# A change to a kernel

A Trainium2 kernel in Tile for eight cores. Each change is traced through the code before it is run; then its result is given, and at the end why.

## The inputs

From the reference program:

~~~python
kernel_name = 'mk_cond_resid_d1_seqx_r4_d7d879'
_drawn_inputs = setup_float32
def setup_float32(seed: int=0):
    np.random.seed(seed)
    _w = jnp.asarray
    def _rec_inputs():
        import jax
        import jax.numpy as jnp
        _rk = jax.random.key(0)
        x = -0.0005207 + 1.001 * jax.random.normal(jax.random.fold_in(_rk, 1), (16, 256, 256), jnp.float32)
        _lenS = 256 - jax.random.randint(jax.random.fold_in(_rk, 7), (16,), 0, max(1, 256 // 4) + 1, jnp.int32)
        _lenS2 = 256 - jax.random.randint(jax.random.fold_in(_rk, 8), (16,), 0, max(1, 256 // 4) + 1, jnp.int32)
        fside_Bx8_0 = jax.random.uniform(jax.random.fold_in(_rk, 11), (16, 8), jnp.float32, 0.0, 0.556406)
        condB_sharedgateprob = jax.random.uniform(jax.random.fold_in(_rk, 12), (16,), jnp.float32, 0.0, 0.794948)
        return (x, fside_Bx8_0, condB_sharedgateprob)
    x, fside_Bx8_0, condB_sharedgateprob = _rec_inputs()
    def _L0_cond_setup():
        import jax, jax.numpy as jnp
        import numpy as np
        E, B, S, D, F = (8, 2, 256, 256, 1024)
        key = jax.random.key(0)
        ks = jax.random.split(key, 9)
        sc_d = 1.0 / np.sqrt(D)
        sc_f = 1.0 / np.sqrt(F)
        hidden_states = jax.random.normal(ks[0], (B, S, D), dtype=jnp.float32)
        gating_probs = jax.nn.softmax(jax.random.normal(ks[1], (B, E), dtype=jnp.float32), axis=-1)
        shared_gate_prob = jax.nn.sigmoid(jax.random.normal(ks[2], (B, 1), dtype=jnp.float32))
        Wg = jax.random.normal(ks[3], (E, D, F), dtype=jnp.float32) * sc_d
        Wu = jax.random.normal(ks[4], (E, D, F), dtype=jnp.float32) * sc_d
        Wd = jax.random.normal(ks[5], (E, F, D), dtype=jnp.float32) * sc_f
        Sg = jax.random.normal(ks[6], (D, F), dtype=jnp.float32) * sc_d
        Su = jax.random.normal(ks[7], (D, F), dtype=jnp.float32) * sc_d
        Sd = jax.random.normal(ks[8], (F, D), dtype=jnp.float32) * sc_f
        return {'hidden_states': hidden_states, 'gating_probs': gating_probs, 'shared_gate_prob': shared_gate_prob, 'Wg': Wg, 'Wu': Wu, 'Wd': Wd, 'Sg': Sg, 'Su': Su, 'Sd': Sd}
    _L0_cond_all = _L0_cond_setup()
    _L0_cond_in = {k: v for k, v in _L0_cond_all.items() if k in ('Wg', 'Wu', 'Wd', 'Sg', 'Su', 'Sd')}
    del _L0_cond_all
    return {'x': x, 'fside_Bx8_0': fside_Bx8_0, 'condB_sharedgateprob': condB_sharedgateprob, 'L0_cond_Wg': _L0_cond_in['Wg'], 'L0_cond_Wu': _L0_cond_in['Wu'], 'L0_cond_Wd': _L0_cond_in['Wd'], 'L0_cond_Sg': _L0_cond_in['Sg'], 'L0_cond_Su': _L0_cond_in['Su'], 'L0_cond_Sd': _L0_cond_in['Sd']}
def setup_float32(seed=0):
    import zlib
    import numpy as np
    out = dict(_drawn_inputs(seed))
    spreads = {}
    factors = {}
    for name, (base, spread) in spreads.items():
        noise = np.random.default_rng([zlib.crc32(name.encode()), seed]).standard_normal(out[name].shape)
        drawn = base * np.exp(spread * noise) if base else spread * noise
        out[name] = jnp.asarray(drawn.astype(out[name].dtype))
    for name, factor in factors.items():
        out[name] = (out[name] * factor).astype(out[name].dtype)
    return out
def setup_inputs():
    return {k: jnp.asarray(v).astype(jnp.bfloat16) for k, v in setup_float32(0).items()}
~~~

## The kernel

This version passes the check below.

~~~python
from contextlib import ExitStack
from concourse import mybir, masks
from concourse.libnrt import PhysicalAddress, logical_to_physical_core_id
from concourse.kernels.custom_comms.operand import get_peer_info
BF = mybir.dt.bfloat16
F32 = mybir.dt.float32
ACT = mybir.ActivationFunctionType
ALU = mybir.AluOpType
ENG = mybir.EngineType
E, F, D = 9, 1024, 256
GROUPS = [list(range(8))]
QUARTERS = [slice(d, d + 64) for d in (0, 128, 64, 192)]
LAG = (5, 6)
TOKENS = (256, 192, 64)
H_SUMS = [[(9, 0, 2, 1), (10, 4, 5, 1)], [(11, 5, 7, 1), (12, 6, 8, 1)], [(13, 2, 6, 1), (14, 7, 8, 1)], [(15, 0, 1, -1),
          (16, 3, 4, -1)], [(17, 1, 10, 1)], [(18, 3, 9, 1)], [(19, 10, 9, 1)], [(20, 16, 12, -1)], [(21, 12, 5,
          -1)], [(22, 14, 2, -1)], [(23, 14, 15, 1)]]
W_SUMS = [[(6, 2, 3, -1), (7, 4, 5, -1)], [(8, 0, 4, 1), (9, 2, 5, 1)], [(10, 2, 4, 1), (11, 3, 5, 1)], [(12, 1, 6, 1)],
          [(13, 0, 7, 1)], [(14, 0, 12, -1)], [(15, 13, 1, -1)], [(16, 1, 3, -1)]]
PRODUCTS = [(17, 1), (11, 5), (18, 6), (19, 12), (20, 2), (21, 9), (13, 7), (5, 11), (12, 10), (22, 13), (23, 0), (9, 14),
            (2, 15), (10, 16), (14, 8)]
C_SUMS = [[15, 1, 9, 1], [16, 5, 15, 1], [17, 3, 13, -1], [18, 6, 16, 1], [19, 4, 14, -1], [20, 11, 17, 1], [21, 18, 20,
          1], [22, 19, 21, 1], [23, 12, 2, -1], [24, 16, 17, 1], [25, 19, 23, 1], [26, 24, 25, 1], [27, 8, 10,
          1], [28, 21, 27, -1], [29, 0, 1, 1], [30, 7, 13, 1], [31, 29, 30, -1], [32, 8, 14, 1], [33, 32, 18,
          -1], [34, 7, 12, -1], [35, 14, 15, -1], [36, 34, 35, 1]]
C_OUT = [(22, 1), (26, 1), (28, 1), (31, 1), (33, 1), (36, 1)]
POOL_GROUPS = (0, 1, 2, 3, 4, 5, 7, 9, 11)
LAG3 = 7
TAIL = 24
LEAD = 1
def input_shard_spec():
    s = ("core_a", "core_b", "hbm")
    return {"x": (s, None, None), "fside_Bx8_0": (s, None), "condB_sharedgateprob": (s,)}
def gather_to_rank0(tc, cc, pieces, waits):
    for arm in tc.SwitchCoreId([ENG.Pool, ENG.SP]):
        node = arm.pa.node_id
        base = arm.logical - arm.logical % 8
        r = arm.logical - base
        pa0 = PhysicalAddress.from_phys(logical_to_physical_core_id(base, node), node_id=node)
        if r:
            peer = get_peer_info(arm.pa, pa0)
            for sem, _, parts, _ in pieces:
                for src, dst in parts:
                    cc.remote_dma(dst(r), src, remote_sem=sem, local_sem=sem, pid=pa0.pnc,
                                  routing_id=pa0.rid, dma_engine_mask=peer.peer_dma_mask)
            for sem, _, parts, _ in pieces:
                cc.wait_inc(sem, bin(peer.peer_dma_mask).count("1") * len(parts),
                            acquire_for_writing=[src for src, _ in parts], block_collective=True)
        else:
            total = 0
            for k in range(1, 8):
                pk = PhysicalAddress.from_phys(logical_to_physical_core_id(base + k, node), node_id=node)
                total += bin(get_peer_info(pk, pa0).peer_dma_mask).count("1")
            for k, piece in enumerate(pieces):
                piece[3](True)
                if k == 0:
                    cc.wait_entry_barrier(synchronizes=[p[1] for p in pieces])
                for sem, sent in waits:
                    if sent[-1] is piece:
                        cc.wait_inc(sem, total * sum(len(p[2]) for p in sent), acquire=[p[1] for p in sent])
                        for p in sent:
                            p[3](False)
def kernel(tc, ins, outs):
    nc = tc.nc
    out = outs[0].rearrange("b s d -> (b s) d").rearrange("(r n) d -> n r d", r=8)
    xrows = ins["x"].rearrange("b s d -> (b s) d")
    x = ins["x"].rearrange("b s d -> (b s) d").rearrange("(q p) d -> p q d", p=128)
    Wg, Wu, Wd = ins["L0_cond_Wg"], ins["L0_cond_Wu"], ins["L0_cond_Wd"]
    Sg, Su, Sd = ins["L0_cond_Sg"], ins["L0_cond_Su"], ins["L0_cond_Sd"]
    with ExitStack() as ctx:
        const = ctx.enter_context(tc.sbuf_pool(name="const", bufs=1))
        work = ctx.enter_context(tc.sbuf_pool(name="work", bufs=3))
        pairs = ctx.enter_context(tc.sbuf_pool(name="pairs", bufs=3))
        keep = ctx.enter_context(tc.sbuf_pool(name="keep", bufs=1))
        pg = ctx.enter_context(tc.psum_pool(name="pg", bufs=3))
        pu = ctx.enter_context(tc.psum_pool(name="pu", bufs=3))
        pacc = ctx.enter_context(tc.psum_pool(name="pacc", bufs=2))
        xs = const.tile([128, 2, D], BF, name="xs")
        wg = [const.tile([128, 2, F], BF, name=f"wg{e}") for e in range(E)]
        wu = [const.tile([128, 2, F], BF, name=f"wu{e}") for e in range(E)]
        wdall = const.tile([128, 8 * E, D], BF, name="wdall")
        wd = [wdall[:, e * 8:(e + 1) * 8] for e in range(E)]
        gsrc = [(Wg[e] if e < 8 else Sg).rearrange("(c p) f -> p c f", p=128) for e in range(E)]
        usrc = [(Wu[e] if e < 8 else Su).rearrange("(c p) f -> p c f", p=128) for e in range(E)]
        dsrc = [(Wd[e] if e < 8 else Sd).rearrange("(c p) f -> p c f", p=128) for e in range(E)]
        gp = const.tile([128, 2, 8], BF, name="gp")
        sg = const.tile([128, 2], BF, name="sg")
        ident = const.tile([128, 128], BF, name="ident")
        warm = const.tile([128, 128], BF, name="warm")
        xq0 = const.tile([128, D], BF, name="xq0")
        xq1 = const.tile([128, 128], BF, name="xq1")
        every = [const.tile([128, 7, 2, D], BF, name=f"every{p}") for p in range(2)]
        every_q = [const.tile([32, 7, D], BF, name=f"every_q{i}") for i in range(2)]
        arrivals = (*every_q[::-1], *every[::-1])
        def load_gu(e, lo, hi):
            f = slice(lo * 128, hi * 128)
            nc.sync.dma_start(out=wg[e][:, :, f], in_=gsrc[e][:, :, f])
            nc.sync.dma_start(out=wu[e][:, :, f], in_=usrc[e][:, :, f])
        def load_d(e, lo, hi):
            nc.sync.dma_start(out=wd[e][:, lo:hi], in_=dsrc[e][:, lo:hi])
        xT = const.tile([128, 2, 2, 128], BF, name="xT")
        xT2 = const.tile([128, 2, 256], BF, name="xT2")
        with tc.manual_schedule(engines={ENG.SP, ENG.Pool, ENG.Activation}):
            nc.gpsimd.dma_start(out=gp[:].rearrange("p b e -> p (b e)"),
                                in_=ins["fside_Bx8_0"].rearrange("b e -> (b e)").partition_broadcast(128))
            nc.gpsimd.dma_start(out=sg[:], in_=ins["condB_sharedgateprob"][:].partition_broadcast(128))
            masks.make_identity(nc, ident[:])
            nc.sync.dma_start(out=xs[:, 0], in_=x[:, 0])
            load_gu(0, 0, 2)
            nc.sync.dma_start_transpose(out=xT[:, 1], in_=xrows[128:256])
            nc.vector.memset(warm[:], 0.0)
            nc.vector.memset(xq0[96:128], 0.0)
            nc.scalar.activation(out=wg[0][:, 0, 256:257], in_=warm[:, 0:1], func=ACT.Silu)
            nc.scalar.dma_start(out=wg[0][:, :, 256:512], in_=gsrc[0][:, :, 256:512])
            nc.scalar.dma_start(out=wu[0][:, :, 256:512], in_=usrc[0][:, :, 256:512])
            load_gu(0, 4, 6)
            load_gu(0, 6, 8)
            load_gu(1, 0, 2)
            load_d(0, 0, 4)
            load_gu(1, 2, 4)
            load_gu(1, 4, 6)
            load_d(0, 4, 8)
            load_gu(1, 6, 8)
            for e in range(2, 4):
                for c in range(0, 8, 4):
                    load_gu(e, c, c + 4)
                    load_d(e - 1, c, c + 4)
            for e in range(4, E + 1):
                for c in range(0, 8, 4 if e == 8 else 8):
                    if e < E:
                        load_gu(e, c, c + (4 if e == 8 else 8))
                for c in range(0, 8, 4):
                    load_d(e - 1, c, c + 4)
                if e == 6:
                    for q in range(2):
                        nc.sync.dma_start_transpose(out=xT2[:, :, q * 128:q * 128 + 128],
                                                    in_=xrows[256 + q * 128:384 + q * 128])
                    for q in range(1, 2):
                        nc.sync.dma_start(out=xs[:, q], in_=x[:, q])
                    nc.sync.dma_start(out=xq0[64:96], in_=xrows[448:480])
                    for dh in range(2):
                        nc.sync.dma_start(out=xq1[64 + dh * 32:96 + dh * 32],
                                          in_=xrows[480:512, dh * 128:(dh + 1) * 128])
        coef = const.tile([128, 2, E], F32, name="coef")
        om = const.tile([128, 2], F32, name="om")
        hsum, wsum, hpair, hsum3, wsum3 = {}, {}, {}, {}, {}
        NH, NW, PRE = len([op for ins in H_SUMS for op in ins]), len([op for ins in W_SUMS for op in ins]), 3
        sm = const.tile([128, 960], F32, name="sm")
        sm7 = sm[:, 0:896].rearrange("p (i t) -> p i t", t=128)
        sm15 = sm[:].rearrange("p (i t) -> p i t", t=64)
        r = [const.tile([128, 128], F32, name=f"r{i}") for i in range(4)]
        def sum_weights(w, v, eng):
            eng.tensor_add(out=w[:, :, 0:2], in0=v[:, :, :, 0:128], in1=v[:, :, :, 128:256])
            eng.tensor_sub(out=w[:, :, 2:4].rearrange("p i a d -> p i (a d)"), in0=v[:, :, 0], in1=v[:, :, 1])
            eng.tensor_add(out=w[:, :, 4], in0=v[:, :, 0, 0:128], in1=v[:, :, 1, 128:256])
        def sum_weights_half(n):
            if n % 2 == 0:
                wsum[-1] = pairs.tile([128, NW * 256], BF, name="wsum", bufs=2)
            w = wsum[-1][:, n % 2 * 1280:n % 2 * 1280 + 1280].rearrange("p (i k d) -> p i k d", i=2, k=5)
            e, c = divmod(n % 18 * 4, 8)
            sum_weights(w, wd[e][:, c:c + 4].rearrange("p (i j) d -> p i j d", j=2),
                        nc.vector)
            wsum[n] = w
        def sum_hidden_half(n):
            t = pairs.tile([128, 15 * 128], BF, name="hsum", bufs=3)[:, 0:1280].rearrange("p (i k d) -> p i k d", i=2, k=5)
            h, m = hpair[n], TOKENS[n // 18] // 2
            nc.vector.tensor_add(out=t[:, :, 0:2, 0:m], in0=h[:, :, 0].rearrange("p i (a d) -> p i a d", a=2),
                                 in1=h[:, :, 1].rearrange("p i (a d) -> p i a d", a=2))
            nc.vector.tensor_sub(out=t[:, :, 2:4, 0:m], in0=h[:, :, :, m:2 * m], in1=h[:, :, :, 0:m])
            nc.vector.tensor_add(out=t[:, :, 4, 0:m], in0=h[:, :, 0, 0:m], in1=h[:, :, 1, m:2 * m])
            hsum[n] = t
        def emit_sum(eng, ins, block, slot, base):
            def term(i):
                idx = [op[i] for op in ins]
                if len(idx) == 1:
                    return block(slice(idx[0], idx[0] + 1)) if idx[0] < base else slot(slice(idx[0] - base, idx[0] - base + 1))
                return block(slice(idx[0], idx[1] + 1, idx[1] - idx[0]))
            lo = ins[0][0] - base
            f = eng.tensor_add if ins[0][3] > 0 else eng.tensor_sub
            f(out=slot(slice(lo, lo + len(ins))), in0=term(1), in1=term(2))
        def weight_steps(g):
            if g == 3:
                w = keep.tile([128, 8 * E * TOKENS[2]], BF, name="h2")[:, 0:NW * 256]
            elif g in POOL_GROUPS:
                w = pairs.tile([128, NW * 256], BF, name="wpre", bufs=PRE)[:]
            else:
                w = pairs.tile([128, NW * 256], BF, name="wsum", bufs=2)[:]
            w = w.rearrange("p (i t d) -> p i t d", t=2, d=128)
            v = wdall[:, g * 6:g * 6 + 6].rearrange("p (t k) (j d) -> p (k j) t d", t=2, j=2)
            wsum3[g] = (v, w)
            for ins in W_SUMS:
                yield lambda ins=ins: emit_sum(nc.gpsimd if g in POOL_GROUPS else nc.vector, ins,
                                               lambda sl: v[:, sl], lambda sl: w[:, sl], 6)
        def hidden_sums(g):
            h = hpair[1, g][:].rearrange("p (t k) (i d) -> p (k i) t d", t=2, i=3)
            t = pairs.tile([128, NH * 128], BF, name="hsum", bufs=3)[:].rearrange("p (i t d) -> p i t d", t=2, d=64)
            hsum3[g] = (h, t)
            for ins in H_SUMS:
                emit_sum(nc.vector, ins, lambda sl: h[:, sl], lambda sl: t[:, sl], 9)
        def down_group(g, part):
            if g == part == 0:
                m_acc[1] = [pacc.tile([128, 8, 64], F32, name=f"m1{i}", tag="acc") for i in range(2)]
            todo = [(tr, m) for tr in range(2) for m in range(15)]
            (h, t), (v, w) = hsum3[g], wsum3[g]
            for tr, m in todo[part * 10:part * 10 + 10]:
                a, b = PRODUCTS[m]
                a = h[:, a, tr] if a < 9 else t[:, a - 9, tr]
                b = v[:, b, tr] if b < 6 else w[:, b - 6, tr]
                nc.tensor.matmul(m_acc[1][m // 8][:, m % 8], b, a, start=g + tr == 0 and m % 8 == 0,
                                 stop=g == 11 and tr == 1, skip_group_check=True)
        def take_group():
            for i in range(2):
                n = 8 - i
                nc.scalar.copy(out=sm15[:, 8 * i:8 * i + n], in_=m_acc[1][i][:, 0:n])
        def combine_group():
            csum = pairs.tile([128, NW * 128], F32, name="csum", tag="wsum", bufs=2)[:].rearrange("p (i t) -> p i t", t=64)
            def ref(i):
                return sm15[:, i] if i < 15 else csum[:, i - 15]
            for d, x0, x1, sign in C_SUMS:
                yield lambda: (nc.gpsimd.tensor_add if sign > 0 else nc.gpsimd.tensor_sub)(
                    out=ref(d), in0=ref(x0), in1=ref(x1))
            for k, (i, sign) in enumerate(C_OUT):
                t, d = divmod(k, 2)
                o = slice(t * 64, (t + 1) * 64)
                yield lambda: (nc.gpsimd.tensor_add if sign > 0 else nc.gpsimd.tensor_sub)(
                    out=yT[:, d, o], in0=xT2[:, d, o], in1=ref(i))
        def down_products(p, k):
            n, i = divmod(p * 36 + k, 2)
            e, c = divmod(k * 2, 8)
            m = TOKENS[p] // 2
            h, t, w = hpair[n][:, i], hsum[n][:, i, :, 0:m], wsum[n][:, i]
            ha, hb = h[:, 0, 0:m], h[:, 1, m:2 * m]
            ba, bb = wd[e][:, c, 0:128], wd[e][:, c + 1, 128:256]
            if k == 0:
                m_acc[p] = [pacc.tile([128, 4, 128], F32, name=f"m{p}{i}", tag="acc") for i in range(2)]
            for m1, (a, b) in enumerate(((t[:, 4], w[:, 4]), (hb, w[:, 2]), (t[:, 0], bb), (t[:, 3], w[:, 1]),
                                         (t[:, 1], ba), (ha, w[:, 3]), (t[:, 2], w[:, 0]))):
                dst = m_acc[p][m1 // 4][:, m1 % 4]
                if p:
                    dst, a, b = dst[:, 0:m], b, a
                nc.tensor.matmul(dst, a, b, start=k == 0 and m1 % 4 == 0, stop=k == 35, skip_group_check=True)
        m_acc = {}
        def take_products(p):
            m = 128 if p == 0 else TOKENS[p] // 2
            for i in range(2):
                n = 4 - i
                nc.scalar.copy(out=sm7[:, 4 * i:4 * i + n, 0:m], in_=m_acc[p][i][:, 0:n, 0:m])
        def combine_products(p, xb, yb):
            m = 128 if p == 0 else TOKENS[p] // 2
            m1, n4, m5, n7, m2, m3, m6 = [sm7[:, i, 0:m] for i in range(7)]
            c11, c12, c21, c22 = [t[:, 0:m] for t in r]
            v = w = nc.gpsimd
            yield lambda: v.tensor_sub(out=c11, in0=m1, in1=n4)
            yield lambda: w.tensor_add(out=c12, in0=m3, in1=m5)
            yield lambda: w.tensor_sub(out=c21, in0=m2, in1=n4)
            yield lambda: w.tensor_sub(out=c22, in0=m1, in1=m2)
            yield lambda: v.tensor_sub(out=c11, in0=c11, in1=m5)
            yield lambda: w.tensor_add(out=c22, in0=c22, in1=m3)
            yield lambda: w.tensor_add(out=yb(1, 0), in0=c21, in1=xb(1, 0))
            yield lambda: w.tensor_add(out=yb(0, 1), in0=c12, in1=xb(0, 1))
            yield lambda: v.tensor_sub(out=c11, in0=c11, in1=n7)
            yield lambda: w.tensor_add(out=c22, in0=c22, in1=m6)
            yield lambda: v.tensor_add(out=yb(0, 0), in0=c11, in1=xb(0, 0))
            yield lambda: w.tensor_add(out=yb(1, 1), in0=c22, in1=xb(1, 1))
        items = [(p, e, c0) for p in range(2) for e in range(E) for c0 in range(0, 8, 2)]
        items += [(2, e, c0) for e in range(E) for c0 in range(0, 8, 4)]
        b = [(2, e, c0) for e in range(E) for c0 in range(0, 8, 2)]
        state = {}
        def project(dst, w, it, q=None):
            p, e, c0 = it
            xt = (lambda k: xT[:, :, k], lambda k: xT2[:, k, 0:192], lambda k: xT2[:, k, 192:256])[p]
            if it == (0, 0, 0):
                for k in range(2):
                    for j in range(2):
                        nc.tensor.matmul(dst[:, j, q * 128:(q + 1) * 128], w[:, k, j * 128:(j + 1) * 128],
                                         xT[:, q, k], start=j + k + q == 0, stop=k == 1, skip_group_check=True)
                return
            for j in range(dst.shape[1]):
                for k in range(2):
                    nc.tensor.matmul(dst[:, j, :], w[:, k, (c0 + j) * 128:(c0 + j + 1) * 128],
                                     xt(k), start=k == 0, stop=k == 1)
        def gate_up(it):
            p, e, c0 = it
            n = TOKENS[p]
            g = pg.tile([128, 2, 256], F32, name="g")[:].rearrange("p j t -> p (j t)")
            u = pu.tile([128, 2, 256], F32, name="u")[:].rearrange("p j t -> p (j t)")
            s = work.tile([128, 2, 256], BF, name="s")[:].rearrange("p j t -> p (j t)")
            v = work.tile([128, 2, 256], BF, name="v")[:].rearrange("p j t -> p (j t)")
            g, u, s, v = [t[:, 0:(4 if p == 2 else 2) * n].rearrange("p (j t) -> p j t", t=n) for t in (g, u, s, v)]
            if it == (0, 0, 0):
                for q in range(2):
                    project(g, wg[e], it, q)
                    project(u, wu[e], it, q)
            else:
                project(g, wg[e], it)
            nc.scalar.activation(out=s, in_=g, func=ACT.Silu)
            if it != (0, 0, 0):
                project(u, wu[e], it)
            if p == 2:
                if "h2" not in state:
                    state["h2"] = keep.tile([128, 8 * E * TOKENS[2]], BF, name="h2")[:].rearrange("p (c t) -> p c t", t=TOKENS[2])
                h2 = state["h2"]
                h = h2[:, e * 8 + c0:e * 8 + c0 + 4]
                nc.vector.scalar_tensor_tensor(out=h, in0=u, scalar=coef[:, 1, e:e + 1], in1=s,
                                               op0=ALU.mult, op1=ALU.mult)
                for c in range(0, 4, 2):
                    state[p, e, c0 + c] = h[:, c:c + 2]
            else:
                k, i = divmod(c0 // 2 + e * 4, 2 + p)
                if i == 0 and p == 0:
                    hpair[k] = pairs.tile([128, 1152], BF, name="hpair", bufs=4)[:, 0:1024].rearrange(
                        "p (i j t) -> p i j t", i=2, j=2)
                elif i == 0:
                    hpair[1, k] = pairs.tile([128, 1152], BF, name="hpair", bufs=4)[:].rearrange("p (c t) -> p c t", t=192)
                h = hpair[1, k][:, 2 * i:2 * i + 2] if p else hpair[k][:, i]
                nc.scalar.activation(out=v, in_=u, func=ACT.Copy, scale=coef[:, p, e:e + 1])
                nc.vector.tensor_mul(out=h, in0=s, in1=v)
                if p and i == 2:
                    hidden_sums(k)
                elif p == 0 and i:
                    sum_hidden_half(k)
                    sum_weights_half(k)
                state[it] = h
        def down_by_fours(pair, acc, t):
            for i, it in enumerate(pair):
                p, e, c0 = it
                h = state[it]
                for j in range(2):
                    o = i * 64 + j * 32
                    nc.tensor.matmul(acc[o:o + 32, :], h[:, j, t:t + 32], wd[e][:, c0 + j, :],
                                     start=e == 0 and c0 < 4, stop=e == E - 1 and c0 >= 4, skip_group_check=True)
        def down_last_quarter(lo, hi, late, t):
            chunks = [(it, j) for it in b for j in range(2)]
            first, rest = chunks[:-TAIL], chunks[-TAIL:]
            n = len(first) // 2 - LEAD
            work = []
            for g in range(4):
                rows = slice(g * 32, (g + 1) * 32)
                dh = slice(g % 2 * 128, (g % 2 + 1) * 128)
                side = first[:n] if g < 2 else first[n:]
                work.append([((lo, hi)[g // 2][rows, :], c, dh, i == 0, i == len(side) - 1) for i, c in enumerate(side)]
                            + [(late[g // 2][rows, :], c, QUARTERS[g], i == 0, i == TAIL - 1)
                               for i, c in enumerate(rest)])
            busy = [0] * 4
            while any(work):
                g = min((g for g in range(4) if work[g]), key=lambda g: (busy[g], g))
                dst, ((p, e, c0), j), d, start, stop = work[g].pop(0)
                nc.tensor.matmul(dst, state[p, e, c0][:, j, t:t + 32], wd[e][:, c0 + j, d], start=start, stop=stop,
                                 skip_group_check=True)
                busy[g] += d.stop - d.start
        y = const.tile([128, 2, D], BF, name="y")
        yT = const.tile([128, 2, TOKENS[1]], BF, name="yT")
        y1 = const.tile([128, 2, D], BF, name="y1")
        def finish(cc, p, ys):
            ev = every[p]
            blocks = [(q, slice(0, min(128, TOKENS[p] - q * 128))) for q in range(2)]
            def store(own):
                for q, o in blocks:
                    rows = out[p * 256 + q * 128:p * 256 + q * 128 + o.stop]
                    if own:
                        nc.sync.dma_start(out=rows[:, 0], in_=ys[o, q])
                    else:
                        nc.sync.dma_start(out=rows[:, 1:8], in_=ev[o, :, q])
            if p == 0:
                parts = [(ys.rearrange("p q d -> p (q d)"), lambda r: ev[:, r - 1].rearrange("p q d -> p (q d)"))]
            else:
                parts = [(ys[o, q], lambda r, q=q, o=o: ev[o, r - 1, q]) for q, o in blocks]
            return cc.sems[p], ev[:].rearrange("p r q d -> p r (q d)"), parts, store
        def finish_third_quarter(cc, acc):
            part = work.tile([128, D], F32, name="part_q0", tag="s")[0:64]
            sums = [work.tile([128, D], F32, name=f"sum_q0{i}", tag="s")[0:32] for i in range(2)]
            yq = const.tile([32, D], BF, name="yq0")
            ev, rows = every_q[0], out[448:480]
            nc.vector.tensor_add(out=part, in0=acc[64:128], in1=xq0[64:128])
            for i in range(2):
                o = slice(i * 32, (i + 1) * 32)
                nc.vector.tensor_add(out=sums[i], in0=acc[o], in1=part[o])
            nc.vector.tensor_add(out=yq[:], in0=sums[0], in1=sums[1])
            def store(own):
                if own:
                    nc.gpsimd.dma_start(out=rows[:, 0], in_=yq[:])
                else:
                    nc.sync.dma_start(out=rows[:, 1:8], in_=ev[:])
            return cc.sems[2], ev[:], [(yq[:], lambda r: ev[:, r - 1])], store
        def fold_last_quarter(lo, hi):
            part = work.tile([128, 256], F32, name="part_q1", tag="v")[0:64, 0:128]
            early = work.tile([128, 256], F32, name="early_q1", tag="v")[:, 0:64]
            for c in range(0, 128, 64):
                nc.vector.tensor_add(out=part[:, c:c + 64], in0=hi[64:128, c:c + 64], in1=xq1[64:128, c:c + 64])
            for i in range(2):
                d = slice(i * 64, (i + 1) * 64)
                nc.vector.tensor_add(out=early[d], in0=lo[0:64, d], in1=part[:, d])
            return early
        def finish_last_quarter(cc, late, early):
            yq = const.tile([128, 64], BF, name="yq1")
            ev, rows = every_q[1], out[480:512]
            for i in range(2):
                rs = slice(i * 64, (i + 1) * 64)
                nc.vector.tensor_add(out=yq[rs], in0=late[i][rs], in1=early[rs])
            parts = [(yq[k * 32:(k + 1) * 32], d) for k, d in enumerate(QUARTERS)]
            own = work.tile([128, 512], BF, name="own_q1", tag="v")[0:32, 0:D]
            for src, d in parts:
                nc.vector.tensor_copy(out=own[:, d], in_=src)
            def store(mine):
                if mine:
                    nc.gpsimd.dma_start(out=rows[:, 0], in_=own)
                else:
                    nc.sync.dma_start(out=rows[:, 1:8], in_=ev[:])
            return cc.sems[3], ev[:], [(src, lambda r, d=d: ev[:, r - 1, d]) for src, d in parts], store
        with tc.manual_schedule(engines={ENG.PE, ENG.DVE, ENG.Activation}):
            dummy = pu.tile([128, 512], F32, name="dummy", tag="u")
            def warmup(n):
                for _ in range(n):
                    nc.tensor.matmul(dummy[:, 0:128], warm[:], warm[:], start=True, stop=True)
            warmup(17)
            for c in range(2):
                pt = pg.tile([128, 128], BF, name=f"pt{c}", tag="g")
                nc.tensor.transpose(pt[:], xs[:, 0, c * 128:(c + 1) * 128], ident[:])
                nc.vector.tensor_copy(out=xT[:, 0, c], in_=pt[:])
            warmup(3)
            nc.vector.tensor_scalar(out=om[:], in0=sg[:], scalar1=-1.0, scalar2=1.0, op0=ALU.mult, op1=ALU.add)
            for blk in range(2):
                nc.vector.tensor_scalar(out=coef[:, blk, 0:8], in0=gp[:, blk, :], scalar1=om[:, blk:blk + 1],
                                        scalar2=None, op0=ALU.mult)
            nc.vector.tensor_copy(out=coef[:, :, 8], in_=sg[:])
            combine = [combine_products(0, lambda t, d: xs[:, t, d * 128:(d + 1) * 128],
                                        lambda t, d: y[:, t, d * 128:(d + 1) * 128]),
                       combine_group()]
            for i, it in enumerate(items):
                gate_up(it)
                if it == (0, 7, 0):
                    for t in arrivals:
                        head = t[0:1].rearrange("p r q d -> p (r q d)") if len(t.shape) == 4 else \
                            t[0:1].rearrange("p r d -> p (r d)")
                        nc.gpsimd.tensor_copy(out=head[:, 0:1], in_=state[0, 7, 0][0:1, 0, 0:1])
                    cc = ctx.enter_context(tc.collective(replica_groups=GROUPS, sems=4,
                                                         shared_outs=[t[:] for t in arrivals]))
                k = i - LAG[0]
                if 0 <= k < 36:
                    down_products(0, k)
                if k == 35:
                    take_products(0)
                if k > 35:
                    for _ in range(2):
                        for step in combine[0]:
                            step()
                            break
                g, part = divmod(i - 36 - LAG3, 3)
                if 0 <= g < 12:
                    down_group(g, part)
                    if (g, part) == (11, 2):
                        take_group()
                if g >= 12:
                    for _ in range(4):
                        for step in combine[1]:
                            step()
                            break
                if it[0] == 0 and it[1] in (2, 3, 4, 5) and it[2] == 0:
                    for step in weight_steps(it[1] - 2):
                        step()
                if i >= 36 and (i - 36) % 3 == 1:
                    g = (i - 36) // 3 + 1
                    if g < 12 and g not in wsum3:
                        for step in weight_steps(g):
                            step()
                if i == 46:
                    first = finish(cc, 0, y[:])
                    gather_to_rank0(tc, cc, [first], [(first[0], [first])])
                if i == 60:
                    nc.tensor.addr_align(256, offset=250)
            pt = pg.tile([128, 2, D], BF, name="y1t", tag="g")
            for d in range(2):
                for t in range(0, TOKENS[1], 32):
                    o = t % 128
                    nc.tensor.transpose(pt[o:o + 32, t // 128, d * 128:(d + 1) * 128], yT[:, d, t:t + 32], ident[:])
            for q in range(2):
                o = slice(0, min(128, TOKENS[1] - q * 128))
                nc.scalar.copy(out=y1[o, q], in_=pt[o, q])
            second = finish(cc, 1, y1[:])
            gather_to_rank0(tc, cc, [second], [(second[0], [second])])
            acc = pacc.tile([128, D], F32, name="acc_q0", tag="acc")
            for i in range(0, 36, 2):
                down_by_fours(b[i:i + 2], acc, 0)
            third = finish_third_quarter(cc, acc)
            lo, hi = [pg.tile([128, 128], F32, name=f"acc_q1{n}", tag="g") for n in ("lo", "hi")]
            late = [pu.tile([128, 64], F32, name=f"acc_q1{n}", tag="u") for n in range(2)]
            down_last_quarter(lo, hi, late, 32)
            early = fold_last_quarter(lo, hi)
            last = finish_last_quarter(cc, late, early)
            nc.sync.clobber_nop(outs=[nc.sync.lower_ap(every[0][:])])
            gather_to_rank0(tc, cc, [third, last], [(p[0], [p]) for p in (third, last)])
~~~

## The check

Each version is built for the chip and then run in the instruction-level simulator with its race detector on. The run must end, and the outputs must be finite and agree with the reference within bounds. A version can fail by a data race, a semaphore race, a deadlock, NaN or inf, wrong values, a read of memory that it has not written, or a refusal by the build. The simulator fills memory that was never written with NaN and refuses most reads of bytes that still belong to an earlier tile. Tile gives a tile its slot at its first write; tiles of one tag take their slots in the order in which the code first writes them, while other ready work may be reordered; a deadlock over slots is found when the kernel is built.

## Change 1, to the kernel above

~~~diff
--- before.py
+++ after.py
@@ -19,11 +19,13 @@
           [(13, 0, 7, 1)], [(14, 0, 12, -1)], [(15, 13, 1, -1)], [(16, 1, 3, -1)]]
 PRODUCTS = [(17, 1), (11, 5), (18, 6), (19, 12), (20, 2), (21, 9), (13, 7), (5, 11), (12, 10), (22, 13), (23, 0), (9, 14),
             (2, 15), (10, 16), (14, 8)]
-C_SUMS = [[15, 1, 9, 1], [16, 5, 15, 1], [17, 3, 13, -1], [18, 6, 16, 1], [19, 4, 14, -1], [20, 11, 17, 1], [21, 18, 20,
-          1], [22, 19, 21, 1], [23, 12, 2, -1], [24, 16, 17, 1], [25, 19, 23, 1], [26, 24, 25, 1], [27, 8, 10,
-          1], [28, 21, 27, -1], [29, 0, 1, 1], [30, 7, 13, 1], [31, 29, 30, -1], [32, 8, 14, 1], [33, 32, 18,
-          -1], [34, 7, 12, -1], [35, 14, 15, -1], [36, 34, 35, 1]]
-C_OUT = [(22, 1), (26, 1), (28, 1), (31, 1), (33, 1), (36, 1)]
+C_SUMS = [(True, 15, 1, 9, 1), (False, 17, 3, 13, -1), (True, 19, 4, 14, -1), (False, 23, 12, 2, -1), (True, 16, 5, 15,
+          1), (False, 20, 11, 17, 1), (True, 27, 8, 10, 1), (False, 25, 19, 23, 1), (True, 18, 6, 16, 1),
+          (False, 24, 16, 17, 1), (True, 29, 0, 1, 1), (True, 21, 18, 20, 1), (False, 30, 7, 13, 1), (True, 32,
+          8, 14, 1), (False, 34, 7, 12, -1), (True, 35, 14, 15, -1), (False, 22, 19, 21, 1), (True, 26, 24, 25,
+          1), (False, 28, 21, 27, -1), (True, 31, 29, 30, -1), (False, 33, 32, 18, -1), (True, 36, 34, 35, 1),
+          (True, -1, 22, None, 1), (False, -2, 26, None, 1), (True, -3, 28, None, 1), (False, -4, 31, None, 1),
+          (True, -5, 33, None, 1), (False, -6, 36, None, 1)]
 POOL_GROUPS = (0, 1, 2, 3, 4, 5, 7, 9, 11)
 LAG3 = 7
 TAIL = 24
@@ -181,7 +183,7 @@
         def weight_steps(g):
             if g == 3:
                 w = keep.tile([128, 8 * E * TOKENS[2]], BF, name="h2")[:, 0:NW * 256]
-            elif g in POOL_GROUPS:
+            elif g in POOL_GROUPS and g != 4:
                 w = pairs.tile([128, NW * 256], BF, name="wpre", bufs=PRE)[:]
             else:
                 w = pairs.tile([128, NW * 256], BF, name="wsum", bufs=2)[:]
@@ -216,14 +218,15 @@
             csum = pairs.tile([128, NW * 128], F32, name="csum", tag="wsum", bufs=2)[:].rearrange("p (i t) -> p i t", t=64)
             def ref(i):
                 return sm15[:, i] if i < 15 else csum[:, i - 15]
-            for d, x0, x1, sign in C_SUMS:
-                yield lambda: (nc.gpsimd.tensor_add if sign > 0 else nc.gpsimd.tensor_sub)(
-                    out=ref(d), in0=ref(x0), in1=ref(x1))
-            for k, (i, sign) in enumerate(C_OUT):
-                t, d = divmod(k, 2)
-                o = slice(t * 64, (t + 1) * 64)
-                yield lambda: (nc.gpsimd.tensor_add if sign > 0 else nc.gpsimd.tensor_sub)(
-                    out=yT[:, d, o], in0=xT2[:, d, o], in1=ref(i))
+            for pool, d, x0, x1, sign in C_SUMS:
+                eng = nc.gpsimd if pool else nc.vector
+                f = eng.tensor_add if sign > 0 else eng.tensor_sub
+                if d >= 0:
+                    yield lambda: f(out=ref(d), in0=ref(x0), in1=ref(x1))
+                else:
+                    t, dh = divmod(-1 - d, 2)
+                    o = slice(t * 64, (t + 1) * 64)
+                    yield lambda: f(out=yT[:, dh, o], in0=xT2[:, dh, o], in1=ref(x0))
         def down_products(p, k):
             n, i = divmod(p * 36 + k, 2)
             e, c = divmod(k * 2, 8)
@@ -440,7 +443,7 @@
                     down_products(0, k)
                 if k == 35:
                     take_products(0)
-                if k > 35:
+                if k > 40:
                     for _ in range(2):
                         for step in combine[0]:
                             step()
@@ -451,19 +454,24 @@
                     if (g, part) == (11, 2):
                         take_group()
                 if g >= 12:
-                    for _ in range(4):
+                    for _ in range(3):
                         for step in combine[1]:
                             step()
                             break
                 if it[0] == 0 and it[1] in (2, 3, 4, 5) and it[2] == 0:
                     for step in weight_steps(it[1] - 2):
                         step()
-                if i >= 36 and (i - 36) % 3 == 1:
-                    g = (i - 36) // 3 + 1
-                    if g < 12 and g not in wsum3:
+                for g, at in ((4, 38), (5, 47), (7, 53), (9, 57), (11, 63)):
+                    if i == at:
                         for step in weight_steps(g):
                             step()
-                if i == 46:
+                for at, g in ((52, 6), (59, 8), (65, 10)):
+                    if i == at:
+                        late_weights = weight_steps(g)
+                    if at <= i < at + 4:
+                        for _, step in zip(range(2), late_weights):
+                            step()
+                if i == 52:
                     first = finish(cc, 0, y[:])
                     gather_to_rank0(tc, cc, [first], [(first[0], [first])])
                 if i == 60:
~~~

### Trace

1. The diff, hunk by hunk.
- `C_SUMS` becomes 28 tuples with a leading engine flag; `C_OUT` is folded in as negative destinations. It touches `sm`, `csum`, `yT`, `xT2`.
- `weight_steps`: g=4 moves from tag `wpre` (bufs 3) to tag `wsum` (bufs 2).
- `combine_group` picks Pool or DVE per tuple.
- The `combine[0]` gate goes from `k > 35` to `k > 40`.
- `combine[1]` issues 3 steps a trip, not 4.
- Weight sums are issued at listed trips; g=6, 8, 10 go two steps at a time.
- The first gather moves from i == 46 to i == 52.

2. Is the new table the same arithmetic? The new order is 15, 17, 19, 23, 16, 20, 27, 25, 18, 24, 29, 21, 30, 32, 34, 35, 22, 26, 28, 31, 33, 36: all 22 destinations, once each. Operands and signs compared one by one agree, for example `(False, 28, 21, 27, -1)` with `[28, 21, 27, -1]` and `(False, 33, 32, 18, -1)` with `[33, 32, 18, -1]`. Producers precede uses: 16 needs 15 (first); 20 needs 17; 25 needs 19 and 23; 18 needs 16; 21 needs 18 and 20; 22 needs 19 and 21; 26 needs 24 and 25; 28 needs 27; 31 needs 29 and 30; 33 needs 32 and 18; 36 needs 34 and 35. Every source index of 15 or more is written by an earlier tuple.

3. Outputs: `divmod(-1 - d, 2)` gives 0 for d=-1 (t=0, dh=0, source 22) and 5 for d=-6 (t=2, dh=1, source 36). The old `enumerate(C_OUT)` gave the same six pairs, and `x1` is None only where it is unused.

4. Late binding: `lambda: f(...)` reads `f`, `d`, `x0`, `x1` from the generator frame. The caller does `step()` and then `break`, so the frame has not advanced when the lambda runs. `combine[1]` keeps the generator alive, so `break` does not close it. The values are right.

5. Do the steps fit in the trips? There are 36+36+18 = 90 items. `g >= 12` holds from i-43 >= 36, so i=79..89, 11 trips × 3 = 33 against 28 steps. The last step falls on trip 10 (i=88), before the `y1t` transposes read `yT`. `take_group()` runs at i=78, ahead of the first step at 79.

6. `combine[0]`: k=i-5 > 40 means i >= 46; trips 46..51 give 2×6 = 12 steps, exactly the 12 yields. `if i == 52:` then calls `finish(cc, 0, y[:])`, so all four `y` quarters have been traced. `sm` was filled at k=35 (i=40), and the next writer of `sm` is `take_group` at 78, on which Tile puts a write-after-read dependency against the Pool reads. Nothing is left unwritten in `y`.

7. Are the weights for each group ready before `down_group`? Part 0 of group g runs at i=43+3g.
- g=0..3: issued at i=8, 12, 16, 20; used from 43, 46, 49, 52.
- g=4 at 38, used at 55; g=5 at 47, used at 58; g=7 at 53, used at 64; g=9 at 57, used at 70; g=11 at 63, used at 76.
- g=6 over 52..55, used at 61; g=8 over 59..62, used at 67; g=10 over 65..68, used at 73.
`W_SUMS` has 8 entries, and 4 trips × 2 steps = 8. In `zip(range(2), late_weights)` the range comes first, so its exhaustion does not swallow a generator item. The three windows do not overlap, so `late_weights` always names the right group. `wsum3[g]` is set at the first `next`, before `down_group(g)` looks it up.

8. Slots of `wsum` (bufs 2). `sum_weights_half` allocates for even n: n=0 at i=1, n=2 at i=5, ..., n=14 at i=29, n=16 at i=33. Tile n=14 is last read at k=31 (i=36), tile n=16 at k=35 (i=40). Then:
- g=4 (i=38, Pool) takes the slot freed at 36.
- g=6 (i=52, DVE) takes the one freed at 40.
- g=8 (59) takes g=4's, last read by `down_group(4, 2)` at 57.
- g=10 (65) takes g=6's, last read at 63.
- `csum` (79) takes g=8's, last read at 69.
Each releaser is traced before its claimant, so no in-order engine waits on work queued behind that wait.

9. Could g=4's Pool write be late and trap the DVE, whose order is fixed? The first write of g=6 must follow g=4's. Pool's g=4 sums need only `wdall` chunks 24..29 and a slot PE frees at i=36; neither needs DVE work of i=52. No cycle follows.

10. Slots of `wpre` (bufs 3), now holding 0, 1, 2, 5, 7, 9, 11. g=5 (47) needs g=0's, read up to 45; g=7 (53) needs g=1's, up to 48; g=9 (57) needs g=2's, up to 51; g=11 (63) needs g=5's, up to 60. All earlier. g=3 uses the single `h2` buffer, read at 52..54; phase 2 claims it at i=72.

11. Sharing `csum` and `sm15` between Pool and DVE: is something unordered? Both engines' accesses go through tile views, and Tile tracks read-after-write, write-after-read and write-after-write and inserts the semaphores. That includes Pool after Pool and DVE after DVE, where the Trainium skill's Vector page warns the pipeline drain alone is not a data fence. The split therefore rests on tracked dependencies, not on queue order.

12. Deadlock through the split: DVE at i=79 runs step 17 (`csum` row 2), which waits for `csum`'s slot, first written by Pool step 15, and for `sm` from ACT at 78. ACT waits on PE `down_group(11, 2)`, traced at 78. Pool's step 15 waits on the same copy. From i=79 on, PE needs DVE to free `u` buffers, but nothing in that wait chain reaches later PE work. Alternating chains such as 18 (Pool), 21 (Pool), 28 (DVE) point backward in trace order only.

13. Could the moved gather trap Pool? The `SwitchCoreId` arms on Pool and SP need `y`, from steps 46..51. Rank 0 waits for the other ranks' sends, which need their own `y`. Pool groups 7, 9, 11 may queue after it and feed PE later; no rank's first send depends on them. The second gather needs `yT`, so it cannot precede the combine steps. Semaphores and counts inside the gather are unaltered.

14. Operand legality: the DVE operands are `sm`, `csum`, `xT2`, `yT`, all SBUF and starting at partition 0, so the quadrant hazard on the Vector page does not arise. fp32 plus bf16 into bf16 is an elementwise add, not an accumulation. `csum` is 11·128 fp32 = 22 rows of 64, matching indices 15..36, and 5632 bytes like its tag mates (11·256·2). No tag grows.

15. Weighing: no fault was found. The riskiest new access is group 4's Pool write into a `wsum` slot that DVE filled and PE read; the trip arithmetic `k = i - LAG[0]` closes it, with the slot's last read at i=36 and the claim at 38. The tightest count is the 8 `W_SUMS` entries in 4 trips × 2 steps, which fits exactly. The forecast is a pass, with a small remainder for the scheduler's treatment of Pool around the moved gather.

Verdict before the run: it passes the check (chance of passing: 90 in 100).

### Result

The version passed the check.

## Why change 1 passed

A near version deadlocked:

~~~text
concourse.bass_interp.DeadlockException: Deadlock detected!
Tile wsum_1643 (needed by I-1644, InstTensorTensor from kernel.py::182) is waiting for a slot of tag 'wsum' (without tag= or offset=, a tile's tag is its name) of pool 'pairs' (bufs=2); all of that tag's slots are held by wsum_1272, wsum_1441.
Tile s_3036 (needed by I-3042, InstActivation from kernel.py::299) is waiting for a slot of tag 's' (without tag= or offset=, a tile's tag is its name) of pool 'work' (bufs=3); all of that tag's slots are held by s_1654, s_1693, s_1721.
[cut]
~~~

From that version to this one:

~~~diff
--- before.py
+++ after.py
@@ -462,8 +462,13 @@
                     for step in weight_steps(it[1] - 2):
                         step()
-                if i >= 36 and (i - 36) % 3 == 1:
-                    g = (i - 36) // 3 + 4
-                    if g < 12 and g not in wsum3:
+                for g, at in ((4, 38), (5, 47), (7, 53), (9, 57), (11, 63)):
+                    if i == at:
                         for step in weight_steps(g):
+                            step()
+                for at, g in ((52, 6), (59, 8), (65, 10)):
+                    if i == at:
+                        late_weights = weight_steps(g)
+                    if at <= i < at + 4:
+                        for _, step in zip(range(2), late_weights):
                             step()
                 if i == 52:
~~~

The delicate place is tag `wsum` with `bufs=2`, because groups 6, 8 and 10 are written there by DVE in fixed order. The rule is from the code: a DVE write must come after the last read of the tile whose slot it takes where PE, to reach that read, needs `tensor_mul` calls behind the write, since a waiting DVE also holds those calls.

`down_group` finishes group g at i = 45+3g. In `((52, 6), (59, 8), (65, 10))` group 8 starts at 59, after group 4's last read at 57, and group 10 starts at 65, after group 6's at 63. Group 6 at 52 follows tile n=16, last read at 40; `csum` at 79 follows group 8, last read at 69.

The near version used `g = (i - 36) // 3 + 4`, so groups 4, 6 and 8 came at 37, 43 and 49. Group 8's first DVE write at 49 then wanted group 4's slot, eight trips before its last read. Likely wsum_1643 is group 8 and wsum_1272 and wsum_1441 are groups 4 and 6. DVE stops, s_1654, s_1693 and s_1721 (likely i=50 to 52) are never consumed, and `s_3036` gets no slot. That deadlock is found at build time, so the near version was never run.

On a chip. No chip run of this version is shown, and a pass in the simulator leaves that open.

The trace in hindsight. The forecast was right. Step 8 decided it: it pairs each `wsum` claim with the last read before it, and its recounted pairs hold: 36/38, 40/52, 57/59, 63/65, 69/79. The near version fails the group 8 pair first, at 49 against 57; its group 10 pair, at 55 against 63, is also wrong, but DVE stops before it. Step 15 ranked group 4's Pool write at 38 as the riskiest access; the near run points to group 8's DVE write, which step 8 had closed. The result settles step 13's doubt for this build and run: the moved gather did not trap Pool.

To carry over. When weight sums are issued earlier or moved between slot tags, compare the trip of each in-order claimant's first write with the trip of the last read of the tile whose slot it takes.
